# A change to a kernel

A Trainium2 kernel in raw Bass. Each change is traced through the code before it is run; then its result is given, and at the end why.

## The inputs

From the reference program:

~~~python
kernel_name = 'mk_conv_seq_d2_conv_nchw128_r2_a7c1d2'
~~~

The reference program's inputs, by name, type and shape:

~~~text
x: float32 [4, 64, 32, 32]
L0_conv_norm_w: float32 [64]
L0_conv_norm_b: float32 [64]
L0_conv_Wq: float32 [64, 64]
L0_conv_bq: float32 [64]
L0_conv_Wk: float32 [64, 64]
L0_conv_bk: float32 [64]
L0_conv_Wv: float32 [64, 64]
L0_conv_bv: float32 [64]
L0_conv_Wo: float32 [64, 64]
L0_conv_bo: float32 [64]
L1_conv_gamma: float32 [64]
L1_conv_beta: float32 [64]
L1_conv_wq: float32 [64, 64]
L1_conv_bq: float32 [64]
L1_conv_wk: float32 [64, 64]
L1_conv_bk: float32 [64]
L1_conv_wv: float32 [64, 64]
L1_conv_bv: float32 [64]
L1_conv_wo: float32 [64, 64]
L1_conv_bo: float32 [64]
~~~

## The kernel

This version passes the check below.

~~~python
from contextlib import ExitStack
import concourse.bass as bass
from concourse import mybir
ALU = mybir.AluOpType
ACT = mybir.ActivationFunctionType
AX = mybir.AxisListType
F32 = mybir.dt.float32
F32R = mybir.dt.float32r
P = 128
C = P // 2
WA = WB = 0
WQ, WK = WA, WA + C
NORM_W, NORM_B, BIAS_QK = P, P + 1, P + 2
VAL_T = P + 3
OUT_W = VAL_T + P
BIAS_O, BIAS_V = OUT_W + P, OUT_W + P + 1
LAYER_COLS = OUT_W + P + 2
EPS = (1e-5, 1e-6)
LAYERS = 2
RING = 3
CHUNKS = 4
QUARTER = P // 4
NEIGHBOUR = [lane ^ 1 for lane in range(32)]
def attention_pair(nc, x, layer_params, consts, out):
    B, _, HALF = x.shape
    N = 2 * HALF
    TILES = N // P
    UNITS = LAYERS * B
    LAST = UNITS - 1
    SCALE = float(C) ** -0.5
    JS = HALF // P
    POOL_ADDS = TILES - 2
    with ExitStack() as ctx:
        def sb(name, shape, dt=F32):
            return ctx.enter_context(nc.sbuf_tensor(name, shape, dt))
        def psum(name, shape):
            return ctx.enter_context(nc.psum_tensor(name, shape, F32))
        def sem(name):
            return ctx.enter_context(nc.semaphore(name))
        xs = sb("xs", [P, (LAYERS + 1) * B * HALF])
        layer = [sb(f"layer{n}", [P, LAYER_COLS]) for n in range(LAYERS)]
        wvo = [sb(f"wvo{n}", [P, P]) for n in range(LAYERS)]
        out_const = [sb(f"out_const{n}", [P, 1]) for n in range(LAYERS)]
        bias_q = [sb(f"bias_q{n}", [P, 1]) for n in range(LAYERS)]
        bias_k = [sb(f"bias_k{n}", [P, 1]) for n in range(LAYERS)]
        const_sb = sb("const_sb", [P, 2 * P])
        ident = const_sb[:, 0:P]
        ones = sb("ones", [P, C])
        ones_r = sb("ones_r", [P, P], F32R)
        minus_half = sb("minus_half", [P, 1])
        warm = sb("warm", [P, 1])
        stats = sb("stats", [P, 24])
        moments = sb("moments", [P, 2])
        neg_mean = sb("neg_mean", [P, 1])
        var_eps = sb("var_eps", [P, 1])
        rstd = sb("rstd", [P, 1])
        gain = sb("gain", [P, UNITS])
        shift = sb("shift", [P, UNITS])
        h = sb("h", [P, HALF])
        q_hi = [sb(f"q_hi{b}", [P, HALF], F32R) for b in range(RING)]
        q_lo = [sb(f"q_lo{b}", [P, HALF], F32R) for b in range(RING)]
        keys = [sb(f"keys{b}", [P, 2 * N], F32R) for b in range(RING)]
        full_q = sb("full_q", [P, HALF])
        full_k = sb("full_k", [P, HALF])
        q_row = [sb(f"q_row{b}", [P, HALF], F32R) for b in range(2)]
        vals = [sb(f"vals{b}", [P, HALF]) for b in range(RING)]
        part_max = [sb(f"part_max{b}", [P, 2 * TILES]) for b in range(2)]
        neg_max = sb("neg_max", [P, TILES])
        max_cols = sb("max_cols", [P, TILES * C])
        max_rows = sb("max_rows", [TILES, P], F32R)
        probs = [sb(f"probs{t}", [P, N]) for t in range(TILES)]
        prob_sum = [sb(f"prob_sum{b}", [P, N]) for b in range(2)]
        attn = [sb(f"attn{b}", [P, HALF]) for b in range(2)]
        den = sb("den", [P, HALF // 2])
        quarter_rden = sb("quarter_rden", [P, HALF // 2])
        rden = sb("rden", [P, HALF])
        ps_scores = [psum(f"ps_scores{b}", [P, N]) for b in range(2)]
        ps_max = psum("ps_max", [P, N])
        ps_attn = psum("ps_attn", [P, HALF])
        ps_misc = psum("ps_misc", [P, HALF])
        x_in = [sem(f"x_in{b}") for b in range(B)]
        params_in = [sem(f"params_in{n}") for n in range(LAYERS)]
        consts_in = sem("consts_in")
        ones_set = sem("ones_set")
        half_set = sem("half_set")
        ones_r_set = sem("ones_r_set")
        wvo_zero = sem("wvo_zero")
        rows_zero = sem("rows_zero")
        cols_zero = sem("cols_zero")
        biases_set = sem("biases_set")
        setup_mm = sem("setup_mm")
        setup_done = sem("setup_done")
        stat_step = sem("stat_step")
        var_ready = sem("var_ready")
        rstd_ready = sem("rstd_ready")
        gain_ready = sem("gain_ready")
        affine_ready = sem("affine_ready")
        h_ready = sem("h_ready")
        proj_mm = sem("proj_mm")
        q_hi_done = sem("q_hi_done")
        k_hi_done = sem("k_hi_done")
        q_full = sem("q_full")
        k_full = sem("k_full")
        q_lo_done = sem("q_lo_done")
        k_lo_done = sem("k_lo_done")
        first_k_hi = sem("first_k_hi")
        first_q_lo = sem("first_q_lo")
        first_k_lo = sem("first_k_lo")
        v_mm = sem("v_mm")
        v_copied = sem("v_copied")
        x_biased = sem("x_biased")
        hi_swapped = [sem(f"hi_swapped{b}") for b in range(RING)]
        lo_swapped = [sem(f"lo_swapped{b}") for b in range(RING)]
        max_mm = sem("max_mm")
        max_done = sem("max_done")
        max_joined = sem("max_joined")
        max_turned = sem("max_turned")
        max_staged = sem("max_staged")
        row_in = [sem(f"row_in{b}") for b in range(2)]
        scores_mm = sem("scores_mm")
        exp_done = sem("exp_done")
        pv_mm = sem("pv_mm")
        first_added = sem("first_added")
        added = sem("added")
        late_added = sem("late_added")
        den_mm = sem("den_mm")
        den_copied = sem("den_copied")
        attn_copied = sem("attn_copied")
        quarter_done = sem("quarter_done")
        rden_in = sem("rden_in")
        rden_done = sem("rden_done")
        normed = sem("normed")
        final_done = sem("final_done")
        stored = sem("stored")
        def slot(unit):
            return slice(unit * HALF, (unit + 1) * HALF)
        def chunk(c):
            return slice(c * HALF // CHUNKS, (c + 1) * HALF // CHUNKS)
        def halves():
            return (slice(0, HALF), slice(HALF, N))
        def ring_count(unit):
            return 32 * (unit // RING + 1)
        def last_row(unit):
            return 32 * (unit // 2) if unit % 2 == 0 else 32 * (unit // 2 + 1)
        HI, LO = slice(0, HALF), slice(HALF, N)
        HI_X, LO_X = slice(N, N + HALF), slice(N + HALF, 2 * N)
        LATE = prob_sum[(LAST + 1) % 2]
        EARLY = 4
        block = ctx.enter_context(nc.Block())
        @block.sync
        def _(sp):
            for b in range(B):
                sp.dma_start(xs[:, slot(b)], x[b]).then_inc(x_in[b], 16)
            def swap_hi(u):
                t = keys[u % RING]
                sp.wait_ge(k_hi_done if u else first_k_hi, u if u else 1)
                sp.dma_start(t[0:C, HI_X].bitcast(F32), t[C:P, HI].bitcast(F32)).then_inc(hi_swapped[u % RING], 16)
                sp.dma_start(t[C:P, HI_X].bitcast(F32), t[0:C, HI].bitcast(F32)).then_inc(hi_swapped[u % RING], 16)
            def swap_lo(u):
                t = keys[u % RING]
                sp.wait_ge(k_lo_done if u else first_k_lo, u if u else 1)
                sp.dma_start(t[0:C, LO_X].bitcast(F32), t[C:P, LO].bitcast(F32)).then_inc(lo_swapped[u % RING], 16)
                sp.dma_start(t[C:P, LO_X].bitcast(F32), t[0:C, LO].bitcast(F32)).then_inc(lo_swapped[u % RING], 16)
            def place_rows(u):
                sp.wait_ge(max_staged, u + 1)
                if u == 1:
                    sp.wait_ge(rows_zero, 1)
                for n in range(2):
                    row = q_row[u % 2][n * C:n * C + 1, :].bitcast(F32).rearrange("p (t n) -> p t n", t=JS)
                    sp.dma_start(row, max_rows[n * JS:(n + 1) * JS, :].bitcast(F32)).then_inc(row_in[u % 2], 16)
            def spread_rden(u):
                sp.wait_ge(quarter_done, 2 * u + 2)
                if u:
                    sp.wait_ge(normed, u)
                for block in range(4):
                    rows = slice(block * QUARTER, (block + 1) * QUARTER)
                    for c in range(2):
                        at = (block // 2 * 2 + c) * QUARTER
                        sp.dma_start(rden[rows, c * HALF // 2:(c + 1) * HALF // 2],
                                     quarter_rden[at:at + QUARTER, :]).then_inc(rden_in, 16)
            def store(image, parts):
                unit = UNITS - B + image
                for part in range(parts):
                    sp.wait_ge(final_done, unit + 1 + part)
                    cols = slice(part * HALF // parts, (part + 1) * HALF // parts)
                    at = (unit + B) * HALF
                    sp.dma_start(out[image, :, cols], xs[:, at + cols.start:at + cols.stop]).then_inc(stored, 16)
            for u in range(2):
                swap_hi(u)
                swap_lo(u)
            for w in range(UNITS):
                if w:
                    spread_rden(w - 1)
                if w + 2 < UNITS:
                    swap_hi(w + 2)
                    swap_lo(w + 2)
                if w + 1 < UNITS:
                    place_rows(w + 1)
                if w > B:
                    store(w - 1 - B, 1)
            store(B - 1, CHUNKS)
            sp.wait_ge(stored, 16 * (B - 1 + CHUNKS))
        @block.gpsimd
        def _(pool):
            pool.memset(ones[:, :], 1.0).then_inc(ones_set, 1)
            pool.memset(minus_half[:, :], -0.5).then_inc(half_set, 1)
            for n in range(LAYERS):
                pool.memset(wvo[n][:, :], 0.0).then_inc(wvo_zero, 1)
            pool.memset(max_cols[:, :], 0.0).then_inc(cols_zero, 1)
            pool.memset(ones_r[:, :].bitcast(F32), 1.0).then_inc(ones_r_set, 1)
            def root(u):
                pool.wait_ge(var_ready, u + 1)
                if u:
                    pool.wait_ge(gain_ready, u)
                pool.tensor_tensor(rstd[:, :], var_eps[:, :], minus_half[:, :], ALU.pow).then_inc(rstd_ready, 1)
            def low_parts_first():
                pool.wait_ge(q_hi_done, 1)
                pool.wait_ge(q_full, 1)
                pool.tensor_tensor(q_lo[0][:, :], full_q[:, :], q_hi[0][:, :].bitcast(F32),
                                   ALU.subtract).then_inc(first_q_lo, 1)
                pool.wait_ge(first_k_hi, 1)
                pool.wait_ge(k_full, 1)
                pool.tensor_tensor(keys[0][:, LO], full_k[:, :], keys[0][:, HI].bitcast(F32),
                                   ALU.subtract).then_inc(first_k_lo, 1)
            def add(u, t):
                pool.wait_ge(exp_done, TILES * u + t + 1)
                if t == 2:
                    pool.wait_ge(first_added, u + 1)
                else:
                    pool.wait_ge(added, POOL_ADDS * u + t - 2)
                total = prob_sum[u % 2]
                pool.tensor_tensor(total[:, :], total[:, :], probs[t][:, :], ALU.add).then_inc(added, 1)
            def finish(u):
                a = attn[u % 2]
                pool.wait_ge(rden_in, 128 * (u + 1))
                pool.wait_ge(attn_copied, u + 1)
                pool.tensor_tensor(a[:, :], a[:, :], rden[:, :], ALU.mult).then_inc(normed, 1)
                pool.wait_ge(normed, u + 1)
                pool.wait_ge(x_biased, u + 1)
                pool.tensor_tensor(xs[:, slot(u + B)], a[:, :], xs[:, slot(u)], ALU.add).then_inc(final_done, 1)
            def finish_last(u):
                a = attn[u % 2]
                at = (u + B) * HALF
                pool.wait_ge(attn_copied, u + 1)
                for c in range(CHUNKS):
                    cols = chunk(c)
                    pool.wait_ge(rden_done, c + 1)
                    pool.tensor_tensor(a[:, cols], a[:, cols], rden[:, cols], ALU.mult).then_inc(normed, 1)
                    pool.wait_ge(normed, u + c + 1)
                    pool.tensor_tensor(xs[:, at + cols.start:at + cols.stop], a[:, cols],
                                       xs[:, u * HALF + cols.start:u * HALF + cols.stop],
                                       ALU.add).then_inc(final_done, 1)
            pool.wait_ge(half_set, 1)
            root(0)
            pool.memset(q_row[1][:, :].bitcast(F32), 0.0).then_inc(rows_zero, 1)
            root(1)
            low_parts_first()
            for u in range(2, B):
                root(u)
            for w in range(UNITS):
                for t in range(2, TILES if w < LAST else EARLY):
                    add(w, t)
                    if t == 3 and w:
                        finish(w - 1)
                    if t == 5 and B <= w + 3 < UNITS:
                        root(w + 3)
            pool.wait_ge(x_biased, UNITS)
            finish_last(LAST)
        @block.scalar
        def _(act):
            act.wait_ge(half_set, 1)
            act.activation(warm[:, :], minus_half[:, :], ACT.Exp)
            act.dma_start(layer[0][:, :], layer_params[0]).then_inc(params_in[0], 16)
            act.dma_start(const_sb[:, :], consts).then_inc(consts_in, 16)
            act.dma_start(layer[1][:, :], layer_params[1]).then_inc(params_in[1], 16)
            def spread_biases(n):
                act.wait_ge(params_in[n], 16)
                for rows in (slice(0, C), slice(C, P)):
                    act.activation(bias_q[n][rows, :], layer[n][0:C, BIAS_QK:BIAS_QK + 1], ACT.Copy)
                    mm = act.activation(bias_k[n][rows, :], layer[n][C:P, BIAS_QK:BIAS_QK + 1], ACT.Copy)
                mm.then_inc(biases_set, 1)
            def apply_norm(u):
                act.wait_ge(affine_ready, u + 1)
                if u:
                    act.wait_ge(v_mm, u)
                act.activation(h[:, :], xs[:, slot(u)], ACT.Identity, bias=shift[:, u:u + 1],
                               scale=gain[:, u:u + 1]).then_inc(h_ready, 1)
            def high_q(u):
                act.wait_ge(biases_set, u // B + 1)
                act.wait_ge(proj_mm, u + 1)
                act.activation(q_hi[u % RING][:, :], ps_scores[0][:, HI], ACT.Identity,
                               bias=bias_q[u // B][:, :]).then_inc(q_hi_done, 1)
            def high_k(u):
                act.activation(keys[u % RING][:, HI], ps_scores[0][:, LO], ACT.Identity,
                               bias=bias_k[u // B][:, :]).then_inc(k_hi_done, 1)
            def whole_q(u):
                act.activation(full_q[:, :], ps_scores[0][:, HI], ACT.Identity,
                               bias=bias_q[u // B][:, :]).then_inc(q_full, 1)
            def whole_k(u):
                act.wait_ge(first_k_hi, 1)
                act.activation(full_k[:, :], ps_scores[0][:, LO], ACT.Identity,
                               bias=bias_k[u // B][:, :]).then_inc(k_full, 1)
            def copy_v(u):
                act.wait_ge(v_mm, u + 1)
                act.activation(vals[u % RING][:, :], ps_misc[:, :], ACT.Copy).then_inc(v_copied, 1)
            def bias_x(u):
                act.wait_ge(setup_done, u // B + 1)
                act.wait_ge(h_ready, u + 1)
                act.activation(xs[:, slot(u)], xs[:, slot(u)], ACT.Identity,
                               bias=out_const[u // B][:, :]).then_inc(x_biased, 1)
            def stage_first(u):
                act.wait_ge(max_turned, u + 1)
                act.activation(q_row[u % 2][:, :], ps_misc[:, :], ACT.Copy).then_inc(max_staged, 1)
            def stage_max(u):
                if u > 1:
                    act.wait_ge(row_in[(u - 1) % 2], last_row(u - 1))
                act.wait_ge(max_turned, u + 1)
                act.activation(max_rows[:, :], ps_misc[0:TILES, 0:P], ACT.Copy).then_inc(max_staged, 1)
            def exp(u, t):
                act.wait_ge(scores_mm, TILES * u + t + 1)
                if u:
                    act.wait_ge(pv_mm, TILES * (u - 1) + t + 1)
                    if t < 2:
                        act.wait_ge(first_added, u)
                    else:
                        act.wait_ge(added, POOL_ADDS * (u - 1) + t - 1)
                act.activation(probs[t][:, :], ps_scores[t % 2][:, :], ACT.Exp, scale=SCALE).then_inc(exp_done, 1)
            def copy_den(u):
                act.wait_ge(den_mm, u + 1)
                if u:
                    act.wait_ge(quarter_done, 2 * u)
                act.activation(den[:, :], ps_misc[:, 0:HALF // 2], ACT.Copy).then_inc(den_copied, 1)
            def copy_attn(u):
                act.wait_ge(pv_mm, TILES * (u + 1))
                if u >= 2:
                    act.wait_ge(final_done, u - 1)
                act.activation(attn[u % 2][:, :], ps_attn[:, :], ACT.Copy).then_inc(attn_copied, 1)
            spread_biases(0)
            apply_norm(0)
            high_q(0)
            whole_q(0)
            whole_k(0)
            copy_v(0)
            apply_norm(1)
            bias_x(0)
            spread_biases(1)
            high_q(1)
            high_k(1)
            copy_v(1)
            bias_x(1)
            stage_first(0)
            for w in range(UNITS):
                prep = w + 2 < UNITS
                exp(w, 0)
                exp(w, 1)
                if prep:
                    apply_norm(w + 2)
                if w:
                    copy_attn(w - 1)
                    copy_den(w - 1)
                exp(w, 2)
                exp(w, 3)
                if prep:
                    high_q(w + 2)
                    high_k(w + 2)
                    bias_x(w + 2)
                    copy_v(w + 2)
                exp(w, 4)
                exp(w, 5)
                if w + 1 < UNITS:
                    stage_max(w + 1)
                exp(w, 6)
                exp(w, 7)
            copy_attn(LAST)
        @block.vector
        def _(dve):
            STEPS = 6
            def own_stats(u):
                if u >= B:
                    dve.wait_ge(final_done, u - B + 1)
                else:
                    dve.wait_ge(x_in[u], 16)
                dve.bn_stats(stats[:, 0:6], xs[:, slot(u)]).then_inc(stat_step, 1)
            def group_stats(u):
                base = STEPS * u
                dve.wait_ge(stat_step, base + 1)
                dve.stream_shuffle(stats[:, 6:12], stats[:, 0:6], NEIGHBOUR).then_inc(stat_step, 1)
                dve.wait_ge(stat_step, base + 2)
                dve.tensor_copy(stats[0:C, 12:24], stats[C:P, 0:12]).then_inc(stat_step, 1)
                dve.tensor_copy(stats[C:P, 12:24], stats[0:C, 0:12]).then_inc(stat_step, 1)
                dve.wait_ge(stat_step, base + 4)
                dve.bn_aggr(moments[:, :], stats[:, :]).then_inc(stat_step, 1)
                dve.wait_ge(stat_step, base + 5)
                if u:
                    dve.wait_ge(rstd_ready, u)
                dve.tensor_scalar(var_eps[:, :], moments[:, 1:2], EPS[u // B], None, ALU.add).then_inc(var_ready, 1)
                dve.tensor_scalar(neg_mean[:, :], moments[:, 0:1], -1.0, None, ALU.mult).then_inc(stat_step, 1)
            def affine(u):
                base = STEPS * u
                p = layer[u // B]
                dve.wait_ge(params_in[u // B], 16)
                dve.wait_ge(rstd_ready, u + 1)
                dve.tensor_scalar(gain[:, u:u + 1], rstd[:, :], p[:, NORM_W:NORM_W + 1], None,
                                  ALU.mult).then_inc(gain_ready, 1)
                dve.wait_ge(gain_ready, u + 1)
                dve.wait_ge(stat_step, base + 6)
                dve.tensor_scalar(shift[:, u:u + 1], neg_mean[:, :], gain[:, u:u + 1], p[:, NORM_B:NORM_B + 1],
                                  ALU.mult, ALU.add).then_inc(affine_ready, 1)
            def high_k_first(u):
                dve.wait_ge(biases_set, 1)
                dve.wait_ge(proj_mm, u + 1)
                dve.tensor_scalar(keys[u % RING][:, HI], ps_scores[0][:, LO], bias_k[u // B][:, :], None,
                                  ALU.add).then_inc(first_k_hi, 1)
            def low_q(u):
                dve.wait_ge(q_hi_done, u + 1)
                dve.scalar_tensor_tensor(out=q_lo[u % RING][:, :], in0=ps_scores[0][:, HI],
                                         scalar=bias_q[u // B][:, :], in1=q_hi[u % RING][:, :].bitcast(F32),
                                         op0=ALU.add, op1=ALU.subtract).then_inc(q_lo_done, 1)
            def low_k(u):
                dve.wait_ge(k_hi_done, u)
                dve.scalar_tensor_tensor(out=keys[u % RING][:, LO], in0=ps_scores[0][:, LO],
                                         scalar=bias_k[u // B][:, :], in1=keys[u % RING][:, HI].bitcast(F32),
                                         op0=ALU.add, op1=ALU.subtract).then_inc(k_lo_done, 1)
            def part(u, m, ps=ps_max):
                crossed, j = divmod(m, JS)
                at = 2 * j + crossed
                dve.wait_ge(max_mm, TILES * u + m + 1)
                dve.tensor_reduce(part_max[u % 2][:, at:at + 2 * JS + 1:2 * JS],
                                  ps[:, :].rearrange("p (g n) -> p g n", g=2), AX.X, ALU.max,
                                  negate=True).then_inc(max_done, 1)
            def join(u, joined):
                dve.wait_ge(max_done, TILES * (u + 1))
                if u > 1:
                    dve.wait_ge(max_turned, u)
                dve.tensor_reduce(joined, part_max[u % 2][:, :].rearrange("p (t s) -> p t s", s=2),
                                  AX.X, ALU.min).then_inc(max_joined, 1)
            def first_add(u):
                dve.wait_ge(exp_done, TILES * u + 2)
                if u >= 2:
                    dve.wait_ge(den_mm, u - 1)
                dve.tensor_tensor(prob_sum[u % 2][:, :], probs[0][:, :], probs[1][:, :],
                                  ALU.add).then_inc(first_added, 1)
            def reciprocal(u, c):
                cols = slice(c * P, (c + 1) * P)
                if c == 0:
                    dve.wait_ge(den_copied, u + 1)
                    if u:
                        dve.wait_ge(rden_in, 128 * u)
                dve.reciprocal(quarter_rden[:, cols], den[:, cols]).then_inc(quarter_done, 1)
            def setup(n):
                dve.wait_ge(setup_mm, n + 1)
                dve.wait_ge(params_in[n], 16)
                dve.wait_ge(wvo_zero, n + 1)
                for half in range(2):
                    rows = slice(half * C, half * C + C)
                    dve.tensor_copy(wvo[n][rows, half * C:half * C + C], ps_attn[rows, 0:C])
                dve.tensor_scalar(out_const[n][:, :], ps_attn[:, C:C + 1],
                                  layer[n][:, BIAS_O:BIAS_O + 1], None, ALU.add).then_inc(setup_done, 1)
            def add_late(t):
                dve.wait_ge(exp_done, TILES * LAST + t + 1)
                if t == EARLY + 1:
                    dve.wait_ge(den_mm, LAST)
                    first = probs[EARLY]
                else:
                    dve.wait_ge(late_added, t - EARLY - 1)
                    first = LATE
                dve.tensor_tensor(LATE[:, :], first[:, :], probs[t][:, :], ALU.add).then_inc(late_added, 1)
            own_stats(0)
            group_stats(0)
            affine(0)
            setup(0)
            own_stats(1)
            group_stats(1)
            high_k_first(0)
            affine(1)
            part(0, 0, ps_max)
            part(0, 1, ps_scores[1])
            part(0, 2, ps_max)
            part(0, 3, ps_scores[1])
            part(0, 4, ps_max)
            part(0, 5, ps_scores[1])
            part(0, 6, ps_max)
            part(0, 7, ps_scores[1])
            dve.wait_ge(cols_zero, 1)
            join(0, max_cols[:, ::C])
            low_q(1)
            low_k(1)
            part(1, 0, ps_max)
            setup(1)
            part(1, 1, ps_scores[1])
            for u in range(2, B):
                own_stats(u)
                group_stats(u)
                affine(u)
            for w in range(UNITS):
                prep = w + 2 < UNITS
                nxt = w + 1 < UNITS
                if nxt:
                    part(w + 1, 2)
                if B <= w + 2 < UNITS:
                    affine(w + 2)
                if nxt:
                    part(w + 1, 3)
                first_add(w)
                if nxt:
                    part(w + 1, 4)
                if w:
                    reciprocal(w - 1, 0)
                if nxt:
                    part(w + 1, 5)
                if w:
                    reciprocal(w - 1, 1)
                if prep:
                    low_q(w + 2)
                    low_k(w + 2)
                if nxt:
                    part(w + 1, 6)
                    part(w + 1, 7)
                    join(w + 1, neg_max[:, :])
                if B <= w + 3 < UNITS:
                    own_stats(w + 3)
                if prep:
                    part(w + 2, 0)
                if B <= w + 3 < UNITS:
                    group_stats(w + 3)
                if prep:
                    part(w + 2, 1)
                if w == LAST:
                    for t in range(EARLY + 1, TILES - 1):
                        add_late(t)
            dve.wait_ge(normed, LAST)
            dve.wait_ge(den_mm, UNITS)
            for c in range(CHUNKS):
                dve.reciprocal(rden[:, chunk(c)], ps_misc[:, chunk(c)]).then_inc(rden_done, 1)
        @block.tensor
        def _(pe):
            def keep_warm(times, ps=ps_scores[1]):
                for _ in range(times):
                    pe.matmul(ps[0:C, 0:C], ones[:, :], ones[:, :], start=True, stop=True)
            def project(u):
                p = layer[u // B]
                pe.wait_ge(h_ready, u + 1)
                first, second = slice(0, C), slice(C, P)
                q, k = ps_scores[0][:, HI], ps_scores[0][:, LO]
                pe.matmul(q[first, :], p[first, WQ:WQ + C], h[first, :], start=True, stop=True)
                pe.matmul(q[second, :], p[second, WQ:WQ + C], h[second, :], start=True, stop=True)
                pe.matmul(k[second, :], p[first, WK:WK + C], h[first, :], start=True, stop=True)
                pe.matmul(k[first, :], p[second, WK:WK + C], h[second, :], start=True, stop=True).then_inc(proj_mm, 1)
            def project_v(u):
                for j in range(JS):
                    cols = slice(j * P, (j + 1) * P)
                    mm = pe.matmul(ps_misc[:, cols], h[:, cols], wvo[u // B][:, :], start=True, stop=True)
                mm.then_inc(v_mm, 1)
            def partial_max(u, m, ps=ps_max):
                crossed, j = divmod(m, JS)
                q, k = q_hi[u % RING], keys[u % RING]
                if m == 0:
                    pe.wait_ge(q_hi_done, u + 1)
                    pe.wait_ge(k_hi_done if u else first_k_hi, u if u else 1)
                if m == JS:
                    pe.wait_ge(hi_swapped[u % RING], ring_count(u))
                tile, side = slice(j * P, (j + 1) * P), HI_X if crossed else HI
                pe.matmul(ps[:, HI], q[0:C, tile], k[0:C, side], start=True, stop=True)
                pe.matmul(ps[:, LO], q[C:P, tile], k[C:P, side], start=True, stop=True).then_inc(max_mm, 1)
            def turn_first(u):
                pe.wait_ge(max_joined, u + 1)
                for j in range(JS):
                    cols = slice(j * P, (j + 1) * P)
                    for n in range(2):
                        at = (n * JS + j) * C
                        mm = pe.matmul(ps_misc[n * C:(n + 1) * C, cols], max_cols[:, at:at + C], ident,
                                       start=True, stop=True)
                mm.then_inc(max_turned, 1)
            def turn_max(u):
                pe.wait_ge(max_joined, u + 1)
                pe.transpose(ps_misc[0:TILES, 0:P], neg_max[:, :], ident).then_inc(max_turned, 1)
            def scores(u, t):
                q, ql, k, row = q_hi[u % RING], q_lo[u % RING], keys[u % RING], q_row[u % 2]
                if t == 0:
                    pe.wait_ge(lo_swapped[u % RING], ring_count(u))
                    pe.wait_ge(q_lo_done if u else first_q_lo, u if u else 1)
                g = TILES * u + t
                if g >= 2:
                    pe.wait_ge(exp_done, g - 1)
                ps = ps_scores[t % 2]
                n, j = divmod(t, JS)
                a, b = (1 - n) * N + j * P, n * N + j * P
                top, low = slice(0, C), slice(C, P)
                left, right = ps[:, HI], ps[:, LO]
                pe.matmul(left, k[top, a:a + P], q[top, :], start=True, stop=False)
                pe.matmul(right, k[low, b:b + P], q[low, :], start=True, stop=False)
                pe.matmul(left, k[top, a:a + P], ql[top, :], start=False, stop=False)
                pe.matmul(right, k[low, b:b + P], ql[low, :], start=False, stop=False)
                pe.matmul(left, k[top, a + HALF:a + HALF + P], q[top, :], start=False, stop=False)
                pe.matmul(right, k[low, b + HALF:b + HALF + P], q[low, :], start=False, stop=False)
                if t == 0:
                    if u:
                        pe.wait_ge(row_in[u % 2], last_row(u))
                    else:
                        pe.wait_ge(max_staged, 1)
                pe.matmul(left, ones_r[top, :], row[top, :], start=False, stop=True)
                pe.matmul(right, ones_r[low, :], row[low, :], start=False, stop=True).then_inc(scores_mm, 1)
            def values(u, t):
                if t == 0:
                    pe.wait_ge(v_copied, u + 1)
                    if u:
                        pe.wait_ge(attn_copied, u)
                pe.wait_ge(exp_done, TILES * u + t + 1)
                n, j = divmod(t, JS)
                v = vals[u % RING][:, j * P + n * C:j * P + n * C + C]
                for half, cols in enumerate(halves()):
                    mm = pe.matmul(ps_attn[half * C:(half + 1) * C, :], v, probs[t][:, cols],
                                   start=(t == 0), stop=(t == TILES - 1))
                mm.then_inc(pv_mm, 1)
            def denominators(u):
                pe.wait_ge(added, POOL_ADDS * (u + 1))
                for q in range(4):
                    mm = pe.matmul(ps_misc[q * QUARTER:(q + 1) * QUARTER, 0:HALF // 2], ones[:, 0:QUARTER],
                                   prob_sum[u % 2][:, q * HALF // 2:(q + 1) * HALF // 2], start=True, stop=True)
                mm.then_inc(den_mm, 1)
            def denominators_last(part):
                if part == 0:
                    pe.wait_ge(den_copied, LAST)
                    pe.wait_ge(added, POOL_ADDS * LAST + EARLY - 2)
                elif part == 1:
                    pe.wait_ge(late_added, TILES - EARLY - 2)
                else:
                    pe.wait_ge(exp_done, TILES * UNITS)
                summed = (prob_sum[LAST % 2], LATE, probs[TILES - 1])[part]
                for half, cols in enumerate(halves()):
                    mm = pe.matmul(ps_misc[half * C:(half + 1) * C, :], ones[:, :], summed[:, cols],
                                   start=(part == 0), stop=(part == 2))
                if part == 2:
                    mm.then_inc(den_mm, 1)
            def setup(n):
                p = layer[n]
                pe.wait_ge(params_in[n], 16)
                pe.matmul(ps_attn[:, 0:C], p[0:C, VAL_T:VAL_T + P], p[0:C, OUT_W:OUT_W + C], start=True, stop=True)
                pe.matmul(ps_attn[:, C:C + 1], p[0:C, OUT_W:OUT_W + P], p[0:C, BIAS_V:BIAS_V + 1],
                          start=True, stop=True).then_inc(setup_mm, 1)
            pe.wait_ge(ones_set, 1)
            keep_warm(20)
            setup(0)
            keep_warm(16)
            project(0)
            pe.wait_ge(setup_done, 1)
            project_v(0)
            partial_max(0, 0, ps_max)
            partial_max(0, 1, ps_scores[1])
            for m in range(2, 5):
                pe.wait_ge(max_done, m - 1)
                partial_max(0, m, (ps_max, ps_scores[1])[m % 2])
            pe.wait_ge(q_full, 1)
            pe.wait_ge(k_full, 1)
            project(1)
            pe.wait_ge(v_copied, 1)
            project_v(1)
            setup(1)
            for m in range(5, TILES):
                pe.wait_ge(max_done, m - 1)
                partial_max(0, m, (ps_max, ps_scores[1])[m % 2])
            pe.wait_ge(consts_in, 16)
            pe.wait_ge(v_copied, 2)
            pe.wait_ge(max_done, TILES - 1)
            partial_max(1, 0, ps_max)
            turn_first(0)
            pe.wait_ge(max_done, TILES)
            partial_max(1, 1, ps_scores[1])
            pe.wait_ge(ones_r_set, 1)
            pe.wait_ge(q_lo_done, 1)
            pe.wait_ge(k_lo_done, 1)
            for w in range(UNITS):
                prep = w + 2 < UNITS
                nxt = w + 1 < UNITS
                def next_max(m):
                    if m < TILES and nxt:
                        pe.wait_ge(max_done, TILES * (w + 1) + m)
                        partial_max(w + 1, m)
                    elif m >= TILES and prep:
                        pe.wait_ge(max_done, TILES * (w + 2) + m - TILES)
                        partial_max(w + 2, m - TILES)
                next_max(2)
                scores(w, 0)
                scores(w, 1)
                next_max(3)
                if w:
                    values(w - 1, 6)
                    values(w - 1, 7)
                    pe.wait_ge(max_staged, w + 1)
                    denominators(w - 1)
                next_max(4)
                scores(w, 2)
                scores(w, 3)
                next_max(5)
                if prep:
                    pe.wait_ge(exp_done, TILES * w + 3)
                    project(w + 2)
                values(w, 0)
                values(w, 1)
                if prep:
                    if w:
                        pe.wait_ge(den_copied, w)
                    project_v(w + 2)
                next_max(6)
                if prep:
                    pe.wait_ge(q_lo_done, w + 2)
                    pe.wait_ge(k_lo_done, w + 2)
                scores(w, 4)
                scores(w, 5)
                next_max(7)
                values(w, 2)
                values(w, 3)
                next_max(8)
                if nxt:
                    if prep:
                        pe.wait_ge(v_copied, w + 3)
                    elif w:
                        pe.wait_ge(den_copied, w)
                    turn_max(w + 1)
                scores(w, 6)
                scores(w, 7)
                next_max(9)
                values(w, 4)
                values(w, 5)
            denominators_last(0)
            values(LAST, 6)
            denominators_last(1)
            denominators_last(2)
            values(LAST, 7)
def pack_layer(np, wq, wk, bq, bk, v_rows, o_cols, bv, bo, norm_w, norm_b):
    C = wq.shape[0]
    p = np.zeros((P, LAYER_COLS), wq.dtype)
    for half, at in enumerate((WA, WB)):
        rows = slice(half * C, half * C + C)
        p[rows, at:at + C] = wq
        p[rows, at + C:at + P] = wk
        p[rows, NORM_W] = norm_w
        p[rows, NORM_B] = norm_b
        p[rows, BIAS_QK] = (bq, bk)[half]
        p[rows, BIAS_O] = bo
        p[0:C, VAL_T + half * C:VAL_T + half * C + C] = v_rows
        p[0:C, OUT_W + half * C:OUT_W + half * C + C] = o_cols
    p[0:C, BIAS_V] = bv
    return p
def kernel(**inputs):
    import numpy as np
    import concourse.bacc as bacc
    from concourse.bass_utils import run_bass_kernel_spmd
    a = {k: np.asarray(v) for k, v in inputs.items()}
    x = a["x"]
    B, C, H, W = x.shape
    half = H * W // 2
    xh = np.ascontiguousarray(x.reshape(B, C, 2, half).transpose(0, 2, 1, 3).reshape(B, 2 * C, half))
    g0 = lambda n: a["L0_conv_" + n]
    g1 = lambda n: a["L1_conv_" + n]
    layers = np.stack([
        pack_layer(np, g0("Wq"), g0("Wk"), g0("bq"), g0("bk"), g0("Wv").T, g0("Wo"), g0("bv"), g0("bo"),
                   g0("norm_w"), g0("norm_b")),
        pack_layer(np, g1("wq").T, g1("wk").T, g1("bq"), g1("bk"), g1("wv"), g1("wo").T, g1("bv"), g1("bo"),
                   g1("gamma"), g1("beta")),
    ])
    per_group = C // 32
    group = np.arange(P) % C // per_group
    consts = np.concatenate([np.eye(P), (group[:, None] == group[None, :]) / (4 * per_group)], 1).astype(np.float32)
    nc = bacc.Bacc("TRN2", target_bir_lowering=False, num_devices=1)
    arrays = {"x_dram": xh, "layers_dram": layers, "consts_dram": consts}
    aps = [nc.dram_tensor(k, v.shape, F32, kind="ExternalInput").ap() for k, v in arrays.items()]
    out = nc.dram_tensor("out_dram", xh.shape, F32, kind="ExternalOutput").ap()
    attention_pair(nc, *aps, out)
    r = run_bass_kernel_spmd(nc, [arrays], core_ids=[0])
    got = r.results[0]["out_dram"]
    return got.reshape(B, 2, C, half).transpose(0, 2, 1, 3).reshape(B, C, H, W)
~~~

## The check

Each version is built for the chip and then run in the instruction-level simulator with its race detector on. The run must end, and the outputs must be finite and agree with the reference within bounds. A version can fail by a data race, a semaphore race, a deadlock, NaN or inf, wrong values, a read of memory that it has not written, or a refusal by the build. The simulator fills memory that was never written with NaN and refuses most reads of bytes that still belong to an earlier tile.

## Change 1, to the kernel above

~~~diff
--- before.py
+++ after.py
@@ -71,7 +71,6 @@
         probs = [sb(f"probs{t}", [P, N]) for t in range(TILES)]
         prob_sum = [sb(f"prob_sum{b}", [P, N]) for b in range(2)]
         attn = [sb(f"attn{b}", [P, HALF]) for b in range(2)]
-        den = sb("den", [P, HALF // 2])
         quarter_rden = sb("quarter_rden", [P, HALF // 2])
         rden = sb("rden", [P, HALF])
         ps_scores = [psum(f"ps_scores{b}", [P, N]) for b in range(2)]
@@ -124,7 +123,6 @@
         added = sem("added")
         late_added = sem("late_added")
         den_mm = sem("den_mm")
-        den_copied = sem("den_copied")
         attn_copied = sem("attn_copied")
         quarter_done = sem("quarter_done")
         rden_in = sem("rden_in")
@@ -142,6 +140,8 @@
             return 32 * (unit // RING + 1)
         def last_row(unit):
             return 32 * (unit // 2) if unit % 2 == 0 else 32 * (unit // 2 + 1)
+        def quarter(q):
+            return slice(q * QUARTER, (q + 1) * QUARTER)
         HI, LO = slice(0, HALF), slice(HALF, N)
         HI_X, LO_X = slice(N, N + HALF), slice(N + HALF, 2 * N)
         LATE = prob_sum[(LAST + 1) % 2]
@@ -172,12 +172,10 @@
                 sp.wait_ge(quarter_done, 2 * u + 2)
                 if u:
                     sp.wait_ge(normed, u)
-                for block in range(4):
-                    rows = slice(block * QUARTER, (block + 1) * QUARTER)
-                    for c in range(2):
-                        at = (block // 2 * 2 + c) * QUARTER
-                        sp.dma_start(rden[rows, c * HALF // 2:(c + 1) * HALF // 2],
-                                     quarter_rden[at:at + QUARTER, :]).then_inc(rden_in, 16)
+                for q in (0, 2):
+                    for block in (q, q + 1):
+                        sp.dma_start(rden[quarter(block), 0:HALF // 2],
+                                     quarter_rden[quarter(q), :]).then_inc(rden_in, 16)
             def store(image, parts):
                 unit = UNITS - B + image
                 for part in range(parts):
@@ -258,12 +256,14 @@
             for u in range(2, B):
                 root(u)
             for w in range(UNITS):
+                if B <= w + 2 < UNITS:
+                    root(w + 2)
                 for t in range(2, TILES if w < LAST else EARLY):
                     add(w, t)
-                    if t == 3 and w:
+                    if t == 4 and w:
                         finish(w - 1)
-                    if t == 5 and B <= w + 3 < UNITS:
-                        root(w + 3)
+                if w == LAST:
+                    finish(w - 1)
             pool.wait_ge(x_biased, UNITS)
             finish_last(LAST)
         @block.scalar
@@ -325,16 +325,19 @@
                     else:
                         act.wait_ge(added, POOL_ADDS * (u - 1) + t - 1)
                 act.activation(probs[t][:, :], ps_scores[t % 2][:, :], ACT.Exp, scale=SCALE).then_inc(exp_done, 1)
-            def copy_den(u):
-                act.wait_ge(den_mm, u + 1)
-                if u:
-                    act.wait_ge(quarter_done, 2 * u)
-                act.activation(den[:, :], ps_misc[:, 0:HALF // 2], ACT.Copy).then_inc(den_copied, 1)
             def copy_attn(u):
                 act.wait_ge(pv_mm, TILES * (u + 1))
                 if u >= 2:
                     act.wait_ge(final_done, u - 1)
                 act.activation(attn[u % 2][:, :], ps_attn[:, :], ACT.Copy).then_inc(attn_copied, 1)
+            def spread_rden(u):
+                act.wait_ge(quarter_done, 2 * u + 2)
+                if u:
+                    act.wait_ge(normed, u)
+                for q in (1, 3):
+                    for block in (q - 1, q):
+                        act.dma_start(rden[quarter(block), HALF // 2:HALF],
+                                      quarter_rden[quarter(q), :]).then_inc(rden_in, 16)
             spread_biases(0)
             apply_norm(0)
             high_q(0)
@@ -357,13 +360,15 @@
                     apply_norm(w + 2)
                 if w:
                     copy_attn(w - 1)
-                    copy_den(w - 1)
                 exp(w, 2)
                 exp(w, 3)
                 if prep:
                     high_q(w + 2)
                     high_k(w + 2)
                     bias_x(w + 2)
+                if w:
+                    spread_rden(w - 1)
+                if prep:
                     copy_v(w + 2)
                 exp(w, 4)
                 exp(w, 5)
@@ -443,10 +448,10 @@
             def reciprocal(u, c):
                 cols = slice(c * P, (c + 1) * P)
                 if c == 0:
-                    dve.wait_ge(den_copied, u + 1)
+                    dve.wait_ge(den_mm, u + 1)
                     if u:
                         dve.wait_ge(rden_in, 128 * u)
-                dve.reciprocal(quarter_rden[:, cols], den[:, cols]).then_inc(quarter_done, 1)
+                dve.reciprocal(quarter_rden[:, cols], ps_misc[:, cols]).then_inc(quarter_done, 1)
             def setup(n):
                 dve.wait_ge(setup_mm, n + 1)
                 dve.wait_ge(params_in[n], 16)
@@ -495,6 +500,9 @@
             for w in range(UNITS):
                 prep = w + 2 < UNITS
                 nxt = w + 1 < UNITS
+                if B <= w + 2 < UNITS:
+                    own_stats(w + 2)
+                    group_stats(w + 2)
                 if nxt:
                     part(w + 1, 2)
                 if B <= w + 2 < UNITS:
@@ -504,11 +512,9 @@
                 first_add(w)
                 if nxt:
                     part(w + 1, 4)
+                    part(w + 1, 5)
                 if w:
                     reciprocal(w - 1, 0)
-                if nxt:
-                    part(w + 1, 5)
-                if w:
                     reciprocal(w - 1, 1)
                 if prep:
                     low_q(w + 2)
@@ -517,13 +523,8 @@
                     part(w + 1, 6)
                     part(w + 1, 7)
                     join(w + 1, neg_max[:, :])
-                if B <= w + 3 < UNITS:
-                    own_stats(w + 3)
                 if prep:
                     part(w + 2, 0)
-                if B <= w + 3 < UNITS:
-                    group_stats(w + 3)
-                if prep:
                     part(w + 2, 1)
                 if w == LAST:
                     for t in range(EARLY + 1, TILES - 1):
@@ -620,7 +621,7 @@
                 mm.then_inc(den_mm, 1)
             def denominators_last(part):
                 if part == 0:
-                    pe.wait_ge(den_copied, LAST)
+                    pe.wait_ge(quarter_done, 2 * LAST)
                     pe.wait_ge(added, POOL_ADDS * LAST + EARLY - 2)
                 elif part == 1:
                     pe.wait_ge(late_added, TILES - EARLY - 2)
@@ -686,12 +687,13 @@
                 if w:
                     values(w - 1, 6)
                     values(w - 1, 7)
-                    pe.wait_ge(max_staged, w + 1)
-                    denominators(w - 1)
                 next_max(4)
                 scores(w, 2)
                 scores(w, 3)
                 next_max(5)
+                if w:
+                    pe.wait_ge(max_staged, w + 1)
+                    denominators(w - 1)
                 if prep:
                     pe.wait_ge(exp_done, TILES * w + 3)
                     project(w + 2)
@@ -699,7 +701,7 @@
                 values(w, 1)
                 if prep:
                     if w:
-                        pe.wait_ge(den_copied, w)
+                        pe.wait_ge(quarter_done, 2 * w)
                     project_v(w + 2)
                 next_max(6)
                 if prep:
@@ -714,8 +716,8 @@
                 if nxt:
                     if prep:
                         pe.wait_ge(v_copied, w + 3)
-                    elif w:
-                        pe.wait_ge(den_copied, w)
+                    else:
+                        pe.wait_ge(quarter_done, 2 * w)
                     turn_max(w + 1)
                 scores(w, 6)
                 scores(w, 7)
~~~

### Trace

1. Hunks in order.
- `den` and `den_copied` are removed; helper `quarter(q)` is added.
- SP `spread_rden` sends only columns 0:256 (quarters 0 and 2, four DMAs on `rden_in`).
- Pool: `root(w + 2)` opens trip w in place of `root(w + 3)` at t==5; `finish(w - 1)` moves from t==3 to t==4, and after the loop for w == LAST.
- ACT: `copy_den` goes; a `spread_rden` for columns 256:512 comes after `bias_x(w + 2)`.
- DVE: `reciprocal` reads `ps_misc` on `den_mm`, after `part(w+1,5)`; `own_stats`/`group_stats(w + 2)` open the trip.
- PE: `denominators(w - 1)` moves behind `next_max(5)`; waits on `den_copied` become `quarter_done` at 2w or 2*LAST.

2. Sizes. `max_rows` is `[TILES, P]`, and the preamble runs `part(0, 7)`, so TILES = 8, N = 1024, HALF = 512, JS = 4, POOL_ADDS = 6. PSUM is 2+2+2+1+1 = 8 banks, unchanged; `ps_misc` is one bank. SBUF shrinks by `den`.

3. Is the spread mapping intact? Before, block b and half c took quarter `block // 2 * 2 + c`: blocks 0,1 from quarters 0 and 1, blocks 2,3 from quarters 2 and 3. Now SP sends 0→blocks 0,1 and 2→2,3 in the left half; ACT sends 1→(0,1) and 3→(2,3) in the right half. All eight pieces exist, and 8×16 = 128 matches `pool.wait_ge(rden_in, 128 * (u + 1))`.

4. Can `rden_in`, now fed by two queues, meet a wait early? The Trainium skill's DMA page warns that overlapping DMAs on one semaphore fill each other's counts. Here the waits are only at the full total of a unit. Unit u+1's DMAs need `quarter_done` 2u+4, whose `reciprocal(u+1, 0)` waits `rden_in` 128(u+1). Both queues also wait `normed` u+1, which follows Pool's wait. No unit's increments mix with another's.

5. `rden` and `quarter_rden` reuse. SP and ACT both wait `normed, u`, so `finish(u-1)` has read `rden`. `reciprocal(u,0)` overwrites `quarter_rden` only after `rden_in` 128u, which covers both queues. The final DVE writes to `rden` wait `normed, LAST`, set by `finish(LAST-1)`. These are ordered.

6. `ps_misc` without the copy. At trip w:
- `denominators(w-1)` waits `max_staged, w + 1`, so ACT's read in `stage_max(w)` is over.
- DVE reads columns 0:128 and 128:256 after `den_mm` w, which is on the last of four matmuls; matmuls complete in order.
- The next PE write is `project_v(w+2)`, after `quarter_done, 2 * w`, which counts both reciprocals.
- At w = LAST-1 there is no `project_v`, and `turn_max` waits `quarter_done` 2w itself.
- At w = LAST, `denominators_last(0)` waits 2*LAST.

ACT does not touch the bank between those points: `copy_v(w+2)` waits `v_mm`. No bank conflict remains. One PSUM fp32 input at partition 0 is legal for VectorE.

7. Which waits went with `copy_den`? `den_mm` moved to the reciprocal; ACT's `quarter_done` guarded only the removed buffer. `copy_attn` keeps `pv_mm` and `final_done`. `first_add(u)` still waits `den_mm, u - 1` before reusing `prob_sum`, and `add_late` still waits `den_mm, LAST`.

8. Does the moved denominator form a cycle? In trip w PE needs `next_max(5)`, hence `part(w+1,4)`, which precedes the reciprocals in DVE's order. `part(w+1,5)` needs PE's `next_max(5)`, before `denominators`. The denominators need `added` 6w (Pool trip w-1) and `max_staged` w+1 (ACT trip w-1). PE then does `project(w+2)` on exp(w,2), and ACT's `high_q` follows. ACT `spread_rden(w-1)` waits `quarter_done` 2w, whose chain needs nothing later in ACT. `project_v` needs the same count, and `copy_v` comes after. Closed.

9. Does `finish(w-1)` at t==4 block? `add(w,4)` needs exp(w,4), which ACT issues after its spread, so all eight DMAs have their triggers ahead. SP's half waits only `quarter_done` and `normed` w-1 from trip w-1. `exp(w,4)` needs `added` 6(w-1)+3, already reached. `copy_attn(w-1)` comes earlier in ACT. At LAST, adds 2 and 3 run and then `finish(LAST-1)`, so every unit finishes once and `normed` counts still fit `u + c + 1`.

10. Early statistics: `own_stats(w+2)` waits `final_done, w + 3 - B`, meaning `finish(w+2-B)`. If B were 3 this would be `finish(w-1)`, which needs reciprocals later in the same DVE trip: a deadlock. But the version before waited in trip w for `finish(w+3-B)`, whose reciprocal runs in DVE trip w+4-B; with B = 3 that would be trip w+1 and it could not have passed. So B is at least 4, and for B = 4 the new wait is for `finish(w-2)`, run in Pool trip w-1 from reciprocals in DVE trip w-1. It is available.

11. Does `root(w+2)` at Pool's trip start close a ring? It waits `var_ready` w+3 from `group_stats(w+2)` at DVE's trip start, and `gain_ready` w+2 from `affine(w+1)` in trip w-1. `group_stats` needs `rstd_ready` w+2, from `root(w+1)` one trip earlier. For the first, u = B at w = B-2, the preamble supplies root and affine B-1. DVE gets to trip w after `part(w+1,1)`, fed by `next_max(9)`, which needs only exps of trip w-1. `affine(w+2)` then feeds ACT's `apply_norm(w+2)`; PE's earlier `next_max(2)` does not depend on it. Units B through LAST are each covered once.

12. State reuse in the statistics: `stats` is rewritten after the earlier `bn_aggr` was waited for through base+5; `var_eps` after `rstd_ready`; `rstd` after `gain_ready`. `neg_mean` of u is rewritten after DVE's waits on `stat_step` in `group_stats(u)`, which compute instructions behind the affine of u-1 on the same engine raise. `bias_x` writes `xs` only after `h_ready`, downstream of the stats read.

13. SP `store` at w > B waits `final_done` w, now later in Pool's trip. SP has already issued that trip's spread, swaps and `place_rows(w+1)`, so nothing needed for `finish(w-1)` is behind it.

14. The riskiest access is DVE's direct read of `ps_misc` next to PE's reuse of the bank; `pe.wait_ge(quarter_done, 2 * w)` closes it. The split DMA count is closed by the 128 total. No fault is found, and a pass is forecast.

Verdict before the run: it passes the check (chance of passing: 88 in 100).

### Result

The version passed the check.

## Why change 1 passed

A near version deadlocked:

~~~text
DeadlockException: Deadlock detected!
simulate(): machine quiescent with 13 timeline(s) still parked — deadlock:
  Core 0: PL waits for DVE, DVE waits for PL.
  Core 0: PL is stuck at I-392 (TensorTensor, kernel.py:246): rden_done (Sem158) is 0 and must be >= 1. DVE I-1250 (Reciprocal, kernel.py:535) would add 1, but comes 1 instruction after I-1249, where DVE is stuck; 3 more instructions would add to it.
  Core 0: DVE is stuck at I-1249 (EventSemaphore, just before kernel.py:535): normed (Sem159) is 6 and must be >= 7. PL I-392 (TensorTensor, kernel.py:246) would add 1, but PL is stuck at it; 3 more instructions would add to it.
  Core 0: ACT is stuck at I-2510 (Even
~~~

From that version to this one:

~~~diff
--- before.py
+++ after.py
@@ -257,10 +257,12 @@
                 root(u)
             for w in range(UNITS):
+                if B <= w + 2 < UNITS:
+                    root(w + 2)
                 for t in range(2, TILES if w < LAST else EARLY):
                     add(w, t)
                     if t == 4 and w:
                         finish(w - 1)
-                    if t == 6 and B <= w + 3 < UNITS:
-                        root(w + 3)
+                if w == LAST:
+                    finish(w - 1)
             pool.wait_ge(x_biased, UNITS)
             finish_last(LAST)
@@ -499,4 +501,7 @@
                 prep = w + 2 < UNITS
                 nxt = w + 1 < UNITS
+                if B <= w + 2 < UNITS:
+                    own_stats(w + 2)
+                    group_stats(w + 2)
                 if nxt:
                     part(w + 1, 2)
@@ -521,10 +526,5 @@
                 if prep:
                     part(w + 2, 0)
-                if B <= w + 3 < UNITS:
-                    own_stats(w + 3)
-                if prep:
                     part(w + 2, 1)
-                if B <= w + 3 < UNITS:
-                    group_stats(w + 3)
                 if w == LAST:
                     for t in range(EARLY + 1, TILES - 1):
~~~

The riskiest spot is the last trip of Pool's loop. Its range is `TILES if w < LAST else EARLY`, and `EARLY = 4`, so trip LAST runs only t = 2 and 3. Moving the call to `if t == 4 and w:` therefore skips `finish(LAST - 1)` there. The added `if w == LAST:` with `finish(w - 1)` after the inner loop restores it, and each unit is finished once. DVE's `dve.wait_ge(normed, LAST)` is then met before `reciprocal` overwrites `rden`, and `finish_last` gets `rden_done`.

The near version lacked that pair. Its message shows the ring: DVE parked with `normed` at 6 and needing 7, which makes LAST 7 and B 4. Pool is parked on `rden_done` 0, at the first multiply of `finish_last`, the next instruction that would raise `normed`. DVE's first `Reciprocal` into `rden` stands behind the unmet wait.

The same diff moved `own_stats`, `group_stats` and `root` too, but the message does not touch them. The passing original was safe because its call stood at t == 3, which the short trip reaches.

The deciding rule, that a call inside a shortened loop runs only if the loop reaches its index, comes from the code. The message confirms it.

The trace in hindsight. Step 9 decided it: "At LAST, adds 2 and 3 run and then `finish(LAST-1)`"; step 5 had named the wait that would have hung.

Step 11 is false where it says `next_max(9)` "needs only exps of trip w-1". It also waits `max_done`, TILES * (w + 1) + 1, from `part(w+1, 0)`, and stands behind `turn_max`, which waits `max_joined`. Those come from DVE's trip w-1, so the conclusion stands.

Step 10 inferred B from the earlier version having passed. The message's 7 gives UNITS 8 and B 4, in line with it.

The pass settles the doubts about rings in steps 8 to 11 for the simulator. A chip run is not run.

To carry over. When a call keyed to a loop index is moved to a later index, check every trip whose range is shortened: the call must still run there, or a later wait on its semaphore count hangs.
